# A change to a kernel

A Trainium2 kernel in raw Bass. Each change is traced through the code before it is run; then its result is given, and at the end why.

## The inputs

The reference program's inputs, by name, type and shape:

~~~text
L0_attn_x: float32 [4, 512, 128]
L0_attn_g1: float32 [128]
L0_attn_b1: float32 [128]
L0_attn_Wqkv_a: float32 [128, 384]
L0_attn_bqkv_a: float32 [384]
L0_attn_Wp_a: float32 [128, 128]
L0_attn_bp_a: float32 [128]
L0_attn_Wqkv_s: float32 [128, 384]
L0_attn_bqkv_s: float32 [384]
L0_attn_Wo_s: float32 [128, 128]
L0_attn_bo_s: float32 [128]
L0_attn_Wo: float32 [128, 128]
L0_attn_bo: float32 [128]
L0_attn_gm: float32 [128]
L0_attn_bm: float32 [128]
L0_attn_W1: float32 [128, 512]
L0_attn_b1m: float32 [512]
L0_attn_W2: float32 [512, 128]
L0_attn_b2m: float32 [128]
L0_ffn_attn_norm_w: float32 [128]
L0_ffn_ffn_norm_w: float32 [128]
L0_ffn_qkv_w: float32 [128, 1536]
L0_ffn_qkv_b: float32 [1536]
L0_ffn_proj_w: float32 [1024, 128]
L0_ffn_proj_b: float32 [128]
L0_ffn_attn_sink: float32 [16]
L0_ffn_gate_w: float32 [128, 32]
L0_ffn_gate_b: float32 [32]
L0_ffn_W_up: float32 [32, 128, 256]
L0_ffn_W_down: float32 [32, 128, 128]
~~~

## The kernel

This version passes the check below. Parts that the changes do not touch are left out, as marked.

~~~python
from contextlib import ExitStack
import concourse.bass as bass
from concourse import mybir
F32 = mybir.dt.float32
BF16 = mybir.dt.bfloat16
F16 = mybir.dt.float16
I32 = mybir.dt.int32
U32 = mybir.dt.uint32
ALU = mybir.AluOpType
ACT = mybir.ActivationFunctionType
AX = mybir.AxisListType
P = 128
D = 128
NB, SEQ = 4, 512
BPS = SEQ // P
# ... lines 16 to 21 left out
PAIRS = HEADS // 2
NE, TOPK, DFF = 32, 4, 128
TILES = NBLK * TOPK + NE
AH, AE = 16, 8
AW = AE + 1
DM = 4 * D
KDUP = 4
LIN_ONE = 1.0001
ROWS = {}
# ... lines 31 to 33 left out
    ROWS[_name] = (_at, _at + _n)
# ... lines 35 to 53 left out
def chained(eng, sem, start=0):
    count = [start]
    def link(ins):
        count[0] += 1
        ins.then_inc(sem, 1)
        eng.wait_ge(sem, count[0])
    link.count = count
# ... lines 61 to 63 left out
        row = ctx.enter_context(nc.sbuf_tensor("rows_1", [1, NROW], F32))
# ... lines 65 to 70 left out
        turned = S("setup_turned")
        spread = S("setup_spread")
        kept = S("setup_kept")
# ... lines 74 to 83 left out
        for dst, at in halves(g.w_qk):
            loads.append((dst, w["L0_ffn_qkv_w"][:, at:at + 4 * DH].rearrange("d (c e) -> d c e", e=DH)))
        qb = w["L0_ffn_qkv_b"].rearrange("(o n) -> o n", o=1)
        for dst, at in halves(qkb[:, 0]):
# ... lines 88 to 90 left out
        for dst, at in ((g.w_proj[0:DH, 0:4, :], 0), (g.w_proj[DH:P, 0:4, :], 256),
                        (g.w_proj[0:DH, 4:8, :], 512), (g.w_proj[DH:P, 4:8, :], 768)):
# ... lines 93 to 120 left out
            def _(sp):
                for dst, src in loads[0::2]:
                    sp.dma_start(dst, src).then_inc(loaded, 16)
            @block.scalar
            def _(act):
                for dst, src in loads[1::2]:
                    act.dma_start(dst, src).then_inc(loaded, 16)
            @block.gpsimd
            def _(pool):
                pool.memset(one[:, :], 1.0).then_inc(made, 1)
# ... lines 131 to 169 left out
def normalise(nc, g, S, tag, src, out, plus=None):
# ... lines 171 to 207 left out
            def _(act):
                act.wait_ge(roots, 4)
                act.activation(st.s[:, :], st.v[:, :], ACT.Sqrt).then_inc(rooted, 1)
                act.wait_ge(roots, 12)
                act.activation(st.s[:, :], st.v2[:, :], ACT.Sqrt).then_inc(rooted, 1)
def sink_attention(nc, g, S, tag):
    with ExitStack() as ctx:
        def sb(name, shape, dt=F32):
            return ctx.enter_context(nc.sbuf_tensor(f"{tag}_{name}", shape, dt))
        hn = sb("hn", [P, BPS, D])
        hT = sb("hT", [P, SEQ])
        qT = sb("qT", [P, QCH, SEQ])
        kz = sb("kz", [P, KVH, SEQ])
# ... lines 221 to 226 left out
        p_high = sb("p_high", [P, 2, 4, P], F16)
        p_low = sb("p_low", [P, 2, 4, P], F16)
# ... lines 229 to 232 left out
        yT = sb("yT", [P, QCH, P])
        scores = g.bank[0:3]
        turned = g.bank[3:5]
        av = g.bank[5:7]
        misc = g.bank[7]
        c = g.c
        ident, ident_bf = c.ident, c.ident_bf
        NP = BPS * PAIRS
# ... lines 241 to 250 left out
        p_turned, p_rounded, p_parted = S(tag + "_p_turned"), S(tag + "_p_rounded"), S(tag + "_p_parted")
        mixed, sink_sum, sinks_exp, y_ready = S(tag + "_mixed"), S(tag + "_sink_sum"), S(tag + "_sinks"), S(tag + "_y")
        y_turned, yT_ready, projected, added = S(tag + "_y_turned"), S(tag + "_yT"), S(tag + "_proj"), S(tag + "_added")
        chain, ones, zeroed = S(tag + "_chain"), S(tag + "_ones"), S(tag + "_zeroed")
        centred = S(tag + "_centred")
        qk_banks = (scores[0:2], turned)
        v_banks = (scores[2], av[0])
        NEXT_NORM, NEXT_TURN, TAIL_TURN, TAIL_PROJECT = 1, 4, 2, 4
        CHAIN = 64
        def keys(blk):
            return P if blk == 0 else 2 * P
# ... lines 262 to 272 left out
                def add_proj(b, blk):
                    dve.wait_ge(projected, b * BPS + blk + 1)
                    at = g.u[:, bass.DynSlice(b * BPS + blk, 1), :].rearrange("p o d -> p (o d)")
                    dve.tensor_tensor(at, misc[:, 0:D], at, ALU.add).then_inc(added, 1)
# ... lines 277 to 301 left out
                    def link(ins):
                        n_link[0] += 1
                        ins.then_inc(chain, 1)
                        dve.wait_ge(chain, b * CHAIN + n_link[0])
# ... lines 306 to 318 left out
                    def part_probs(n):
                        m = 2 * keys(n // PAIRS)
                        dve.wait_ge(p_rounded, b * NP + n + 1)
                        dve.tensor_tensor(p_low[:, n % 2, 0:m // P, :], turned[n % 2][:, 0:m].rearrange("p (j q) -> p j q", q=P),
                                          p_high[:, n % 2, 0:m // P, :], ALU.subtract).then_inc(p_parted, 1)
# ... lines 324 to 377 left out
                def scale_rows(b):
                    act.wait_ge(hT_turned, b + 1)
                    act.activation(hT[:, :], misc[:, :], ACT.Copy, scale=c.col("attn_w")).then_inc(hT_ready, 1)
                def copy_y(b, j):
                    act.wait_ge(y_turned, b * 2 * BPS + j + 1)
                    if j % 2 == 0 and j >= 2:
                        act.wait_ge(projected, b * BPS + j // 2)
                    act.activation(yT[:, 4 * (j % 2):4 * (j % 2) + 4, :], misc[:, :].rearrange("p (j q) -> p j q", q=P),
                                   ACT.Copy).then_inc(yT_ready, 1)
# ... lines 387 to 438 left out
                def turn_rows(b):
                    pe.wait_ge(normed, b + 1)
                    for j in range(BPS):
                        last = pe.transpose(misc[:, j * P:(j + 1) * P], hn[:, j, :], ident)
                    last.then_inc(hT_turned, 1)
# ... lines 444 to 455 left out
                def project(b, blk):
                    pe.wait_ge(yT_ready, b * 2 * BPS + 2 * blk + 2)
                    for ch in range(QCH):
                        last = pe.matmul(misc[:, 0:D], yT[:, ch, :], g.w_proj[:, ch, :], start=ch == 0, stop=ch == QCH - 1)
                    last.then_inc(projected, 1)
# ... lines 461 to 562 left out
        def sb(name, shape, dt=F32):
            return ctx.enter_context(nc.sbuf_tensor(f"{tag}_{name}", shape, dt))
        hn = sb("rms_rows", [P, NBLK, D])
# ... lines 566 to 569 left out
        at = sb("top_at_f", [P, NBLK, 8])
# ... lines 571 to 593 left out
        chain, squared, rooted = S(tag + "_r_chain"), S(tag + "_r_squared"), S(tag + "_r_sqrt")
        rows_ready, rows_out, turned, hT_ready = (S(tag + "_r_" + n) for n in ("rows", "rows_out", "turned", "hT"))
# ... lines 596 to 613 left out
            def _(sp):
                for q in range(4):
                    sp.wait_ge(rows_ready, q + 1)
                    sp.dma_start(g.rows_dram.rearrange("(i p) d -> p i d", p=P)[:, 4 * q:4 * q + 4, :],
                                 hn[:, 4 * q:4 * q + 4, :]).then_inc(rows_out, 16)
                sp.wait_ge(rows_out, 64)
# ... lines 620 to 700 left out
                link(dve.tensor_scalar(le[:, :], tile_end[:, :], c.f("cols")[:, 0:1], None, ALU.is_le))
# ... lines 702 to 726 left out
        def sb(name, shape, dt=F32):
            return ctx.enter_context(nc.sbuf_tensor(f"{tag}_{name}", shape, dt))
        idx = sb("tile_tokens", [P, U], U32)
        fence = sb("tile_fence", [1, 1])
        rows = sb("tile_rows", [P, U, D])
# ... lines 732 to 740 left out
        x_turned, x_ready, upped, silued = (S(tag + "_e_" + n) for n in ("x_turned", "x", "upped", "silu"))
# ... lines 742 to 842 left out
def combine(nc, g, S, tag, before):
    r = g.routing
    with ExitStack() as ctx:
        def sb(name, shape, dt=F32):
            return ctx.enter_context(nc.sbuf_tensor(f"{tag}_{name}", shape, dt))
        BLKS = 2
        N = BLKS * TOPK
        fetched_before = before * NBLK // BLKS * 16
        idx = sb("c_slots", [P, N], U32)
        fence = sb("c_fence", [1, 1])
        rows = sb("c_rows", [P, N, D])
        weight = sb("c_weight", [P, N])
        idx_ready, added, started = (S(tag + "_c_" + n) for n in ("idx", "added", "started"))
# ... lines 856 to 884 left out
def setup_attention(nc, g, w, S):
    with ExitStack() as ctx:
        wa = ctx.enter_context(nc.sbuf_tensor("l_wqkv_a", [P, 3 * D], F32))
        ws = ctx.enter_context(nc.sbuf_tensor("l_wqkv_s", [P, 3 * D], F32))
        rows = ctx.enter_context(nc.sbuf_tensor("l_bias_rows", [1, 4, D], F32))
        wide = ctx.enter_context(nc.sbuf_tensor("l_bias_wide", [1, 17, P], F32))
        one = ctx.enter_context(nc.sbuf_tensor("l_one", [1, 1], F32))
        loaded, chain, made, spread, kept = (S("l_setup_" + n) for n in ("loaded", "chain", "made", "spread", "kept"))
# ... lines 893 to 895 left out
        for k, (name, at) in enumerate((("L0_attn_bqkv_a", 0), ("L0_attn_bqkv_a", D), ("L0_attn_bqkv_s", 0), ("L0_attn_bqkv_s", D))):
            loads.append((rows[:, k, :], w[name][at:at + D].rearrange("(o n) -> o n", o=1)))
        with nc.Block() as block:
            @block.sync
            def _(sp):
                for dst, src in loads:
                    sp.dma_start(dst, src).then_inc(loaded, 16)
            @block.vector
            def _(dve):
# ... lines 905 to 910 left out
                for k, (src, at) in enumerate(((wa, 0), (wa, D), (ws, 0), (ws, D))):
                    for t in range(KDUP):
                        dst = g.w_dup[:, k, :].rearrange("p (h t e) -> p h t e", t=KDUP, e=AE)
                        last = dve.tensor_copy(dst[:, :, t, :], src[:, at:at + D].rearrange("p (h e) -> p h e", e=AE))
                        dst = wide[:, 4 * k:4 * k + 4, :].rearrange("p c (h t e) -> p (c h) t e", t=KDUP, e=AE)
# ... lines 916 to 918 left out
                dve.tensor_copy(g.w_tok[:, 0:D], ws[:, D:2 * D])
                dve.tensor_copy(g.w_tok[:, D:2 * D], wa[:, 2 * D:])
                link(dve.tensor_copy(g.w_tok[:, 2 * D:], ws[:, 2 * D:]))
                link(dve.tensor_tensor(g.col[:, COLS["bp_a"]:COLS["bp_a"] + 1], g.c.col("bp_a"), g.c.col("bo_s"), ALU.add))
                dve.sem_inc(made, 1)
                dve.wait_ge(spread, 1)
                link(dve.tensor_copy(g.dup_bias[:, 0:17], g.bank[0][:, 0:17]))
                dve.tensor_scalar(g.dup_bias[:, 17:34], g.dup_bias[:, 0:17], LIN_ONE - 1.0, None, ALU.add).then_inc(kept, 1)
            @block.tensor
            def _(pe):
                pe.wait_ge(made, 1)
                for k in range(17):
                    last = pe.matmul(g.bank[0][:, k:k + 1], wide[:, k, :], one[:, :], start=True, stop=True)
                last.then_inc(spread, 1)
def window_and_linear(nc, g, S):
    with ExitStack() as ctx:
        def sb(name, shape, dt=F32):
            return ctx.enter_context(nc.sbuf_tensor("l_" + name, shape, dt))
        QA, KA, QS, KS = range(4)
        NCK = 4
# ... lines 939 to 946 stand in the diff
        ktok = sb("ktok", [P, BPS, D])
        kz = sb("kz", [P, BPS, D])
        ke = sb("ke", [P, BPS, D])
        kf = sb("kf", [P, 2, D])
        va = sb("va", [P, BPS, AH, AW])
# ... lines 952 to 958 stand in the diff
        yy = sb("yy", [P, 2, 2, D])
        yT = sb("yT", [P, 2, P])
        mT = sb("mT", [P, P])
        scores, turned = g.bank[0:2], g.bank[2:4]
        lin_bank, win_out, lin_out, misc = g.bank[4:8]
        zbank = (turned[0], turned[1], lin_bank, win_out)
        tbank = (scores[0], scores[1], lin_out, misc)
        c = g.c
# ... lines 967 to 982 stand in the diff
            j, up = pr % 4, pr // 4
            return j, 2 * up, (8 * up + j, 8 * up + 4 + j)
        with nc.Block() as block:
            @block.vector
# ... lines 987 to 1024 stand in the diff
                            i = k % 2
# ... lines 1026 to 1055 stand in the diff
                            dve.wait_ge(l_mixed, b * NQ + m - 1)
                        dve.tensor_tensor(linT[:, m % 2], lin_bank[:, :].rearrange("p (h q) -> p h q", q=P),
                                          c.f("causal_t").unsqueeze(1).broadcast_to([P, 4, P]), ALU.mult).then_inc(l_masked, 1)
                    def outs(blk):
                        i = blk % 2
                        dve.wait_ge(mixed, b * NP + (blk + 1) * PAIRS)
                        if blk >= 2:
                            dve.wait_ge(y_turned, b * BPS + blk - 1)
                        a = win_out[:, 0:AH * AW].rearrange("p (h e) -> p h e", e=AW)
                        link(dve.reciprocal(den[:, 0, :], a[:, :, AE]))
                        dve.tensor_tensor(yy[:, i, 0, :].rearrange("p (h e) -> p h e", e=AE), a[:, :, 0:AE],
                                          den[:, 0, :].unsqueeze(2).broadcast_to([P, AH, AE]), ALU.mult).then_inc(w_out, 1)
                        dve.wait_ge(l_mixed, b * NQ + 4 * blk + 4)
                        a = lin_out[:, 0:AH * AW].rearrange("p (h e) -> p h e", e=AW)
                        link(dve.tensor_scalar(den[:, 1, :], a[:, :, AE], 1e-6, None, ALU.add))
# ... lines 1071 to 1121 stand in the diff
                        if n >= 2:
                            act.wait_ge(p_turned, b * NP + n - 1)
                        w = keys(blk)
                        for h in range(2):
# ... lines 1126 to 1163 stand in the diff
                            pe.wait_ge(z_used, b * 9 + k - 12 + 1)
# ... lines 1165 to 1172 stand in the diff
                        for j in range(m + 1):
# ... lines 1174 to 1184 stand in the diff
                        rows = slice(32 * j, 32 * j + 32)
                        for h in range(2):
                            last = pe.matmul(bank[:, h * w:(h + 1) * w], dup[rows, QA, ck + h, blk * P:(blk + 1) * P],
                                             dup[rows, KA, ck + h, (blk + 1) * P - w:(blk + 1) * P], start=False, stop=h == 1)
                        last.then_inc(scored, 1)
                    def turn(n):
# ... lines 1191 to 1198 stand in the diff
                                at = (h * nk + j) * P
                                last = pe.transpose(turned[n % 2][:, at:at + P], probs[:, n % 2, h, j * P:(j + 1) * P], c.ident)
# ... lines 1201 to 1220 stand in the diff
                            last = pe.matmul(lin_bank[:, ck * P:(ck + 1) * P], dup[rows, KS, ck, cols], dup[rows, QS, ck, cols],
                                             start=True, stop=True)
                        last.then_inc(l_scored, 1)
                    def lin_mix(m):
                        blk, j = divmod(m, 4)
                        pe.wait_ge(l_masked, b * NQ + m + 1)
                        if j == 0 and blk:
                            pe.wait_ge(l_out, b * BPS + blk)
                            pe.matmul(lin_out[:, 0:AH * AW], qcT[:, blk * P:(blk + 1) * P], state[:, blk - 1, :], start=True, stop=False)
                        for ck in range(4):
                            head = 4 * ck + j
                            last = pe.matmul(lin_out[:, head * AW:(head + 1) * AW], linT[:, m % 2, ck, :], vs[:, blk, head, :],
                                             start=blk == 0, stop=blk == 0 or (ck == 3 and j == 3))
                        last.then_inc(l_mixed, 1)
                    score(0)
# ... lines 1236 to 1270 stand in the diff
            return ctx.enter_context(nc.sbuf_tensor("m_" + name, shape, dt))
        NCK = DM // P
        hn = sb("hn", [P, BPS, D])
        hT = sb("hT", [P, SEQ])
        mid = sb("mid", [P, NCK, SEQ])
        c = g.c
        start, normed, turned, hT_ready, upped, gelued, downed, added, chain = (
            S("m_" + n) for n in ("start", "normed", "turned", "hT", "upped", "gelu", "downed", "added", "chain"))
        rows, ups, downs = g.bank[0], g.bank[1:5], g.bank[5:7]
        with nc.Block() as block:
            @block.vector
            def _(dve):
                dve.tensor_tensor(g.x[:, :, :], g.x[:, :, :], g.u[:, :, :], ALU.add).then_inc(start, 1)
                dve.wait_ge(start, 1)
                dve.tensor_tensor(g.x[:, :, :], g.x[:, :, :], c.row("b2m").unsqueeze(1).broadcast_to([P, NBLK, D]), ALU.add).then_inc(start, 1)
                dve.wait_ge(start, 2)
                with dve.Fori(0, NB) as b:
                    blks = bass.DynSlice(b * BPS, BPS)
                    dve.tensor_tensor(hn[:, :, :], g.u[:, blks, :],
                                      g.stat.mean[:, blks].unsqueeze(2).broadcast_to([P, BPS, D]), ALU.subtract).then_inc(chain, 1)
# ... lines 1291 to 1295 left out
                    for blk in range(BPS):
                        dve.wait_ge(downed, b * BPS + blk + 1)
                        at = g.x[:, bass.DynSlice(b * BPS + blk, 1), :].rearrange("p o d -> p (o d)")
                        dve.tensor_tensor(at, downs[blk % 2][:, 0:D], at, ALU.add).then_inc(added, 1)
            @block.scalar
            def _(act):
                with act.Fori(0, NB) as b:
                    for k in range(NCK):
                        act.wait_ge(upped, b * NCK + k + 1)
                        act.activation(mid[:, k, :], ups[k][:, :], ACT.Gelu, bias=c.col(f"b1m{k}")).then_inc(gelued, 1)
# ... lines 1306 to 1324 left out
def build(nc, w, out):
    with ExitStack() as ctx:
        g = Shared()
        def sb(name, shape, dt=F32):
            return ctx.enter_context(nc.sbuf_tensor(name, shape, dt))
        half_sems = {}
        def S(name):
            if name[:3] not in ("f1_", "f2_"):
                return ctx.enter_context(nc.semaphore(name))
            if name[3:] not in half_sems:
                half_sems[name[3:]] = ctx.enter_context(nc.semaphore("ffn_" + name[3:]))
            return half_sems[name[3:]]
# ... lines 1337 to 1346 left out
        g.dup_bias = sb("dup_bias", [P, 34])
        g.w_qs = sb("w_qs", [P, D])
        g.w_tok = sb("w_tok", [P, 3 * D])
        g.w_p = sb("w_p", [P, D])
        g.w_os = sb("w_os", [P, D])
        g.w_o = sb("w_o", [P, D])
# ... lines 1353 to 1356 left out
        g.col = sb("col", [P, NCOL])
        g.row = sb("row", [P, NROW])
        g.neg_sink = sb("neg_sink", [P, HEADS])
        g.qk_bias = sb("qk_bias", [P, 2 * NCH])
        g.bank = [ctx.enter_context(nc.psum_tensor(f"bank{i}", [P, 512], F32)) for i in range(8)]
# ... lines 1362 to 1364 left out
        st.mean, st.v, st.v2, st.s, st.t, st.r, st.rr = (
            sb("st_" + n, [P, NBLK]) for n in ("mean", "var", "var2", "root", "work", "r", "rr"))
# ... lines 1367 to 1372 left out
        g.rows_dram = nc.dram_tensor("rows", (NBLK * P, D), F32, kind="Internal").ap()
        g.y_dram = nc.dram_tensor("expert_rows", (TILES * P, D), F32, kind="Internal").ap()
        def f(name):
            a, b = CONST_F32[name]
            return g.const[:, a:b]
# ... lines 1378 to 1380 left out
        def col(name):
            return g.col[:, COLS[name]:COLS[name] + 1]
        c = g.c = Shared()
        c.ident, c.cos, c.sin = f("ident"), f("cos"), f("sin")
        c.ident_bf, c.band, c.first = h("ident"), h("band"), h("first")
        c.col, c.f, c.h = col, f, h
        c.row = lambda name: g.row[:, ROWS[name][0]:ROWS[name][1]]
# ... lines 1388 to 1395 left out
                    def _(pool):
                        for name, sem in half_sems.items():
                            if not name.startswith(("e_gathered", "c_fetched")):
                                pool.sem_clear(sem)
# ... lines 1400 to 1412 left out
            def _(sp):
                sp.dma_start(out.rearrange("b (n p) d -> p (b n) d", p=P), g.x[:, :, :]).then_inc(stored, 16)
                sp.wait_ge(stored, 16)
# ... lines 1416 to 1477 left out
~~~

## The check

Each version is built for the chip and then run in the instruction-level simulator with its race detector on. The run must end, and the outputs must be finite and agree with the reference within bounds. A version can fail by a data race, a semaphore race, a deadlock, NaN or inf, wrong values, a read of memory that it has not written, or a refusal by the build. The simulator fills memory that was never written with NaN and refuses most reads of bytes that still belong to an earlier tile.

## Change 1, to the kernel above

~~~diff
--- before.py
+++ after.py
@@ -939,8 +939,9 @@
         hn = sb("hn", [P, BPS, D])
         xT = sb("xT", [P, SEQ])
         dup = sb("dup", [P, 4, NCK, SEQ], F16)
-        whole = sb("whole", [P, 2, SEQ])
-        high = sb("high", [P, 2, SEQ], F16)
+        R = 4
+        whole = sb("whole", [P, R, SEQ])
+        high = sb("high", [P, R, SEQ], F16)
         raised = sb("raised", [P, 2, SEQ])
         floor = sb("floor", [P, 2, SEQ])
         qcT = sb("qcT", [P, SEQ])
@@ -952,7 +953,11 @@
         vs = sb("vs", [P, BPS, AH, AW])
         state = sb("state", [P, BPS - 1, AH * AW])
         probs = sb("probs", [P, 2, 2, 2 * P])
-        probsT = sb("probsT", [P, 2, 4, P])
+        va_high = sb("va_high", [P, BPS, AH, AW], F16)
+        va_low = sb("va_low", [P, BPS, AH, AW], F16)
+        p_high = sb("p_high", [P, 2, 4, P], F16)
+        p_low = sb("p_low", [P, 2, 4, P], F16)
+        fence = sb("fence", [P, 2])
         linT = sb("linT", [P, 2, 4, P])
         neg = sb("neg_max", [P, BPS, PAIRS, 2])
         den = sb("den", [P, 2, AH])
@@ -967,16 +972,31 @@
         NP, NQ, NZ, NS = BPS * PAIRS, BPS * 4, 17, 16
         ones, normed, x_turned, x_ready = (S("l_" + n) for n in ("ones", "normed", "x_turned", "x"))
         z_made, z_copied, z_used, q_made = (S("l_" + n) for n in ("z_made", "z_copied", "z_used", "q_made"))
-        high_made, dup_made = S("l_high"), S("l_dup")
+        high_made, dup_v, dup_p, fenced = (S("l_" + n) for n in ("high", "dup_v", "dup_p", "fenced"))
+        va_rounded, va_parted, centred = (S("l_" + n) for n in ("va_rounded", "va_parted", "centred"))
         t_made, t_biased, k_exped, t_ready = (S("l_" + n) for n in ("t_made", "t_biased", "k_exped", "t_ready"))
         st_made, st_ready = S("l_st_made"), S("l_st")
         scored, maxed, probed, p_turned = (S("l_" + n) for n in ("scored", "maxed", "probs", "p_turned"))
-        p_copied_a, p_copied_v, mixed = (S("l_" + n) for n in ("p_copied_a", "p_copied_v", "mixed"))
+        p_rounded, p_parted, mixed = (S("l_" + n) for n in ("p_rounded", "p_parted", "mixed"))
         l_scored, l_masked, l_mixed, l_out, w_out = (S("l_" + n) for n in ("l_scored", "l_masked", "l_mixed", "l_out", "w_out"))
         y_turned, yT_ready, m_made, m_ready, projected, added = (
             S("l_" + n) for n in ("y_turned", "yT", "m_made", "m", "projected", "added"))
         chain = S("l_chain")
-        CHAIN = 17
+        CHAIN, NLINK = 12, BPS
+        keyed = S("l_keyed")
+        NEXT_NORM, NEXT_TURN = 1, 4
+        BY_DVE = (1, 3, 5, 7)
+        def wait_split(eng, b, k):
+            n = sum(i <= k for i in BY_DVE)
+            if k in BY_DVE:
+                eng.wait_ge(dup_v, b * len(BY_DVE) + n)
+            else:
+                eng.wait_ge(dup_p, b * (NS - len(BY_DVE)) + k + 1 - n)
+        def split(eng, k):
+            kind, ck = divmod(k, NCK)
+            sign = c.f("cols")[:, 1:2] if kind in (QA, QS) else c.f("cols")[:, 2:3]
+            return eng.scalar_tensor_tensor(dup[:, kind, ck, :], high[:, k % R, :], sign, whole[:, k % R, :],
+                                            ALU.mult, ALU.add)
         def keys(blk):
             return P if blk == 0 else 2 * P
         def pair_heads(pr):
@@ -987,38 +1007,32 @@
             def _(dve):
                 dve.memset(va[:, :, :, AE:AW], 1.0).then_inc(ones, 1)
                 dve.memset(vs[:, :, :, AE:AW], 1.0).then_inc(ones, 1)
-                with dve.Fori(0, NB) as b:
-                    n_link = [0]
-                    def link(ins):
-                        n_link[0] += 1
-                        ins.then_inc(chain, 1)
-                        dve.wait_ge(chain, b * CHAIN + n_link[0])
+                def rows_norm(b):
                     blks = bass.DynSlice(b * BPS, BPS)
-                    link(dve.tensor_tensor(hn[:, :, :], g.x[:, blks, :],
-                                           g.stat.mean[:, blks].unsqueeze(2).broadcast_to([P, BPS, D]), ALU.subtract))
+                    dve.tensor_tensor(hn[:, :, :], g.x[:, blks, :],
+                                      g.stat.mean[:, blks].unsqueeze(2).broadcast_to([P, BPS, D]), ALU.subtract).then_inc(centred, 1)
+                    dve.wait_ge(centred, b + 1)
                     dve.tensor_tensor(hn[:, :, :], hn[:, :, :],
                                       g.stat.rr[:, blks].unsqueeze(2).broadcast_to([P, BPS, D]), ALU.mult).then_inc(normed, 1)
-                    def split(k):
-                        dve.wait_ge(high_made, b * NS + k + 1)
-                        if k < 2 * NCK:
-                            dve.wait_ge(z_copied, b * NZ + k + 1)
-                        kind, ck = divmod(k, NCK)
-                        sign = c.f("cols")[:, 1:2] if kind in (QA, QS) else c.f("cols")[:, 2:3]
-                        dve.scalar_tensor_tensor(dup[:, kind, ck, :], high[:, k % 2, :], sign, whole[:, k % 2, :],
-                                                 ALU.mult, ALU.add).then_inc(dup_made, 1)
-                    def token_rows(blk):
-                        dve.wait_ge(t_made, b * BPS + blk + 1)
-                        a = ROWS["bk_s"][0]
-                        bank = tbank[blk]
-                        for k, dst in ((1, va), (2, vs)):
-                            dve.tensor_tensor(dst[:, blk, :, 0:AE], bank[:, k * D:(k + 1) * D].rearrange("p (h e) -> p h e", e=AE),
-                                              g.row[:, a + k * D:a + (k + 1) * D].rearrange("p (h e) -> p h e", e=AE), ALU.add)
-                        dve.tensor_tensor(kz[:, blk, :], bank[:, 0:D], g.row[:, a:a + D], ALU.add).then_inc(t_biased, 1)
-                    def token_keys(blk):
-                        dve.wait_ge(k_exped, b * BPS + blk + 1)
-                        i = blk % 2
-                        link(dve.tensor_scalar(kf[:, i, :], kz[:, blk, :], LIN_ONE - 1.0, LIN_ONE - 1.0, ALU.add, ALU.max))
-                        dve.scalar_tensor_tensor(ktok[:, blk, :], ke[:, blk, :], 1.0, kf[:, i, :], ALU.min, ALU.add).then_inc(t_ready, 1)
+                def token_rows(b, blk):
+                    dve.wait_ge(t_made, b * BPS + blk + 1)
+                    a = ROWS["bk_s"][0]
+                    bank = tbank[blk]
+                    for k, dst in ((1, va), (2, vs)):
+                        dve.tensor_tensor(dst[:, blk, :, 0:AE], bank[:, k * D:(k + 1) * D].rearrange("p (h e) -> p h e", e=AE),
+                                          g.row[:, a + k * D:a + (k + 1) * D].rearrange("p (h e) -> p h e", e=AE), ALU.add)
+                    dve.tensor_tensor(kz[:, blk, :], bank[:, 0:D], g.row[:, a:a + D], ALU.add).then_inc(t_biased, 1)
+                def token_keys(b, blk):
+                    dve.wait_ge(k_exped, b * BPS + blk + 1)
+                    i = blk % 2
+                    dve.tensor_scalar(kf[:, i, :], kz[:, blk, :], LIN_ONE - 1.0, LIN_ONE - 1.0, ALU.add, ALU.max).then_inc(keyed, 1)
+                    dve.wait_ge(keyed, b * NLINK + blk + 1)
+                    dve.scalar_tensor_tensor(ktok[:, blk, :], ke[:, blk, :], 1.0, kf[:, i, :], ALU.min, ALU.add).then_inc(t_ready, 1)
+                def add_proj(b, blk):
+                    dve.wait_ge(projected, b * BPS + blk + 1)
+                    at = g.u[:, bass.DynSlice(b * BPS + blk, 1), :].rearrange("p o d -> p (o d)")
+                    dve.tensor_tensor(at, misc[:, 0:D], at, ALU.add).then_inc(added, 1)
+                def products(b, tail):
                     for k in range(NZ):
                         if k >= 2 * NCK:
                             dve.wait_ge(z_copied, b * NZ + k + 1)
@@ -1026,30 +1040,43 @@
                             dve.tensor_scalar(floor[:, i, :], zbank[k % 4][:, :], g.dup_bias[:, 17 + k:18 + k], LIN_ONE - 1.0,
                                               ALU.add, ALU.max).then_inc(z_used, 1)
                             dve.wait_ge(z_used, b * 9 + k - 8 + 1)
-                            dst = whole[:, i, :] if k < NS else qcT[:, :]
+                            if k < NS:
+                                wait_split(dve, b, k - R)
+                            dst = whole[:, k % R, :] if k < NS else qcT[:, :]
                             dve.scalar_tensor_tensor(dst, raised[:, i, :], 1.0, floor[:, i, :], ALU.min, ALU.add).then_inc(q_made, 1)
-                        if 1 <= k:
-                            split(k - 1)
-                        if k in (4, 5, 6, 7):
-                            token_rows(k - 4)
-                        if k in (6, 7, 8, 9):
-                            token_keys(k - 6)
+                        if k - 1 in BY_DVE:
+                            dve.wait_ge(high_made, b * NS + k)
+                            dve.wait_ge(z_copied, b * NZ + k)
+                            split(dve, k - 1).then_inc(dup_v, 1)
+                        if k == 5 and tail is not None:
+                            add_proj(tail, BPS - 1)
+                        if 5 <= k < 5 + BPS:
+                            token_rows(b, k - 5)
+                        if 7 <= k < 7 + BPS:
+                            token_keys(b, k - 7)
+                        if k == 13:
+                            dve.wait_ge(va_rounded, b + 1)
+                            dve.tensor_tensor(va_low[:, :, :, :], va[:, :, :, :], va_high[:, :, :, :], ALU.subtract).then_inc(va_parted, 1)
                     dve.wait_ge(st_made, b + 1)
                     dve.tensor_tensor(state[:, :, :], misc[:, 0:(BPS - 1) * AH * AW].rearrange("p (m n) -> p m n", n=AH * AW),
                                       c.f("blockdiag").unsqueeze(1).broadcast_to([P, BPS - 1, AH * AW]), ALU.mult).then_inc(st_ready, 1)
+                def pairs(b, last):
+                    n_link = [0]
+                    def link(ins):
+                        n_link[0] += 1
+                        ins.then_inc(chain, 1)
+                        dve.wait_ge(chain, b * CHAIN + n_link[0])
                     def row_max(n):
                         blk, pr = divmod(n, PAIRS)
                         dve.wait_ge(scored, b * NP + n + 1)
                         w = keys(blk)
                         dve.tensor_reduce(neg[:, blk, pr, :], scores[n % 2][:, 0:2 * w].rearrange("p (h k) -> p h k", h=2),
                                           AX.X, ALU.max, negate=True).then_inc(maxed, 1)
-                    def copy_probs(n):
-                        blk = n // PAIRS
-                        dve.wait_ge(p_turned, b * NP + n + 1)
-                        if n >= 2:
-                            dve.wait_ge(mixed, b * NP + n - 1)
-                        m = 2 * keys(blk)
-                        dve.tensor_copy(probsT[:, n % 2, 0:m // P, :], turned[n % 2][:, 0:m].rearrange("p (j q) -> p j q", q=P)).then_inc(p_copied_v, 1)
+                    def part_probs(n):
+                        m = 2 * keys(n // PAIRS)
+                        dve.wait_ge(p_rounded, b * NP + n + 1)
+                        dve.tensor_tensor(p_low[:, n % 2, 0:m // P, :], turned[n % 2][:, 0:m].rearrange("p (j q) -> p j q", q=P),
+                                          p_high[:, n % 2, 0:m // P, :], ALU.subtract).then_inc(p_parted, 1)
                     def causal(m):
                         dve.wait_ge(l_scored, b * NQ + m + 1)
                         if m >= 2:
@@ -1071,51 +1098,85 @@
                         link(dve.reciprocal(den[:, 1, :], den[:, 1, :]))
                         dve.tensor_tensor(yy[:, i, 1, :].rearrange("p (h e) -> p h e", e=AE), a[:, :, 0:AE],
                                           den[:, 1, :].unsqueeze(2).broadcast_to([P, AH, AE]), ALU.mult).then_inc(l_out, 1)
-                    def add_proj(blk):
-                        dve.wait_ge(projected, b * BPS + blk + 1)
-                        at = g.u[:, bass.DynSlice(b * BPS + blk, 1), :].rearrange("p o d -> p (o d)")
-                        ins = dve.tensor_tensor(at, misc[:, 0:D], at, ALU.add)
-                        ins.then_inc(added, 1)
                     row_max(0)
-                    for n in range(NP + 6):
+                    for n in range(NP + 2):
                         if n + 1 < NP:
                             row_max(n + 1)
-                        if (n - 1) % 2 == 1 and 0 <= n - 1 < NP:
-                            copy_probs(n - 1)
+                        if 0 <= n - 1 < NP:
+                            part_probs(n - 1)
                         if n < NP and n % 2 == 0:
                             causal(n // 2)
                         if n >= PAIRS + 1 and (n - PAIRS - 1) % PAIRS == 0:
                             outs((n - PAIRS - 1) // PAIRS)
                         if n >= PAIRS + 5 and (n - PAIRS - 5) % PAIRS == 0:
-                            add_proj((n - PAIRS - 5) // PAIRS)
+                            add_proj(b, (n - PAIRS - 5) // PAIRS)
+                        if n == NEXT_NORM and not last:
+                            rows_norm(b + 1)
                     assert n_link[0] == CHAIN, n_link[0]
+                rows_norm(0)
+                products(0, None)
+                with dve.Fori(0, NB - 1) as b:
+                    pairs(b, False)
+                    products(b + 1, b)
+                pairs(NB - 1, True)
+                add_proj(NB - 1, BPS - 1)
+            @block.gpsimd
+            def _(pool):
+                pool.memset(fence[:, :], 0.0).then_inc(fenced, 1)
+                pool.wait_ge(fenced, 1)
+                def splits(b):
+                    mine = [k for k in range(NS) if k not in BY_DVE]
+                    for i, k in enumerate(mine):
+                        pool.wait_ge(high_made, b * NS + k + 1)
+                        pool.tensor_tensor(fence[:, 0:1], fence[:, 1:2], fence[:, 1:2], ALU.add).then_inc(fenced, 1)
+                        if k < 2 * NCK:
+                            pool.wait_ge(z_copied, b * NZ + k + 1)
+                            pool.tensor_tensor(fence[:, 0:1], fence[:, 1:2], fence[:, 1:2], ALU.add).then_inc(fenced, 1)
+                        split(pool, k).then_inc(dup_p, 1)
+                splits(0)
+                with pool.Fori(0, NB - 1) as b:
+                    splits(b + 1)
             @block.scalar
             def _(act):
-                with act.Fori(0, NB) as b:
+                def scale_rows(b):
                     act.wait_ge(x_turned, b + 1)
                     act.activation(xT[:, :], misc[:, :], ACT.Identity, scale=c.col("g1"), bias=c.col("b1")).then_inc(x_ready, 1)
+                def copy_y(b, blk):
+                    act.wait_ge(y_turned, b * BPS + blk + 1)
+                    act.activation(yT[:, :, :], misc[:, 0:2 * P].rearrange("p (j q) -> p j q", q=P), ACT.Copy).then_inc(yT_ready, 1)
+                def copy_m(b, blk):
+                    act.wait_ge(m_made, b * BPS + blk + 1)
+                    act.activation(mT[:, :], misc[:, 0:P], ACT.Identity, bias=c.col("bp_a")).then_inc(m_ready, 1)
+                def products(b, tail):
                     for k in range(NZ):
                         act.wait_ge(z_made, b * NZ + k + 1)
                         bias = g.dup_bias[:, k:k + 1]
                         if k < 2 * NCK:
-                            if k >= 2:
-                                act.wait_ge(dup_made, b * NS + k - 1)
-                            act.activation(high[:, k % 2, :], zbank[k % 4][:, :], ACT.Identity, bias=bias).then_inc(high_made, 1)
-                            act.activation(whole[:, k % 2, :], zbank[k % 4][:, :], ACT.Identity, bias=bias).then_inc(z_copied, 1)
+                            if k >= R:
+                                wait_split(act, b, k - R)
+                            act.activation(high[:, k % R, :], zbank[k % 4][:, :], ACT.Identity, bias=bias).then_inc(high_made, 1)
+                            act.activation(whole[:, k % R, :], zbank[k % 4][:, :], ACT.Identity, bias=bias).then_inc(z_copied, 1)
                         else:
                             if k >= 10:
                                 act.wait_ge(q_made, b * 9 + k - 10 + 1)
                             act.activation(raised[:, k % 2, :], zbank[k % 4][:, :], ACT.Exp, bias=bias).then_inc(z_copied, 1)
                         if k > 2 * NCK:
                             act.wait_ge(q_made, b * 9 + k - 8)
-                            act.wait_ge(dup_made, b * NS + k - 2)
-                            act.activation(high[:, (k - 1) % 2, :], whole[:, (k - 1) % 2, :], ACT.Copy).then_inc(high_made, 1)
-                        if k in (5, 6, 7, 8):
-                            blk = k - 5
+                            wait_split(act, b, k - 1 - R)
+                            act.activation(high[:, (k - 1) % R, :], whole[:, (k - 1) % R, :], ACT.Copy).then_inc(high_made, 1)
+                        if k == 1 and tail is not None:
+                            copy_y(tail, BPS - 1)
+                        if k == 3 and tail is not None:
+                            copy_m(tail, BPS - 1)
+                        if 6 <= k < 6 + BPS:
+                            blk = k - 6
                             act.wait_ge(t_biased, b * BPS + blk + 1)
                             if blk >= 2:
                                 act.wait_ge(t_ready, b * BPS + blk - 1)
                             act.activation(ke[:, blk, :], kz[:, blk, :], ACT.Exp).then_inc(k_exped, 1)
+                        if k == 11:
+                            act.activation(va_high[:, :, :, :], va[:, :, :, :], ACT.Copy).then_inc(va_rounded, 1)
+                def pairs(b, last):
                     def exps(n):
                         blk, pr = divmod(n, PAIRS)
                         act.wait_ge(maxed, b * NP + n + 1)
@@ -1126,38 +1187,63 @@
                             last = act.activation(probs[:, n % 2, h, 0:w], scores[n % 2][:, h * w:(h + 1) * w], ACT.Exp,
                                                   bias=neg[:, blk, pr, h:h + 1])
                         last.then_inc(probed, 1)
-                    def copy_probs(n):
+                    def round_probs(n):
                         blk = n // PAIRS
                         act.wait_ge(p_turned, b * NP + n + 1)
                         if n >= 2:
                             act.wait_ge(mixed, b * NP + n - 1)
                         m = 2 * keys(blk)
-                        act.activation(probsT[:, n % 2, 0:m // P, :], turned[n % 2][:, 0:m].rearrange("p (j q) -> p j q", q=P),
-                                       ACT.Copy).then_inc(p_copied_a, 1)
-                    for n in range(NP + 6):
+                        act.activation(p_high[:, n % 2, 0:m // P, :], turned[n % 2][:, 0:m].rearrange("p (j q) -> p j q", q=P),
+                                       ACT.Copy).then_inc(p_rounded, 1)
+                    for n in range(NP + 1):
                         if n < NP:
                             exps(n)
-                        if (n - 1) % 2 == 0 and 0 <= n - 1 < NP:
-                            copy_probs(n - 1)
+                        if n >= 1:
+                            round_probs(n - 1)
                         m = n - PAIRS - 2
-                        if m >= 0 and m % PAIRS == 0:
-                            blk = m // PAIRS
-                            act.wait_ge(y_turned, b * BPS + blk + 1)
-                            act.activation(yT[:, :, :], misc[:, 0:2 * P].rearrange("p (j q) -> p j q", q=P), ACT.Copy).then_inc(yT_ready, 1)
-                        if m >= 0 and m % PAIRS == 1:
-                            blk = m // PAIRS
-                            act.wait_ge(m_made, b * BPS + blk + 1)
-                            act.activation(mT[:, :], misc[:, 0:P], ACT.Identity, bias=c.col("bp_a")).then_inc(m_ready, 1)
+                        if n < NP and m >= 0 and m % PAIRS == 0:
+                            copy_y(b, m // PAIRS)
+                        if n < NP and m >= 0 and m % PAIRS == 1:
+                            copy_m(b, m // PAIRS)
+                        if n == NEXT_TURN + 1 and not last:
+                            scale_rows(b + 1)
+                scale_rows(0)
+                products(0, None)
+                with act.Fori(0, NB - 1) as b:
+                    pairs(b, False)
+                    products(b + 1, b)
+                pairs(NB - 1, True)
+                copy_y(NB - 1, BPS - 1)
+                copy_m(NB - 1, BPS - 1)
             @block.tensor
             def _(pe):
                 pe.wait_ge(ones, 2)
-                with pe.Fori(0, NB) as b:
+                def turn_rows(b):
                     pe.wait_ge(normed, b + 1)
                     for j in range(BPS):
                         last = pe.transpose(misc[:, j * P:(j + 1) * P], hn[:, j, :], c.ident)
                     last.then_inc(x_turned, 1)
+                def turn_y(b, blk):
+                    pe.wait_ge(l_out, b * BPS + blk + 1)
+                    if blk:
+                        pe.wait_ge(added, b * BPS + blk)
+                    for q in range(2):
+                        last = pe.transpose(misc[:, q * P:(q + 1) * P], yy[:, blk % 2, q, :], c.ident)
+                    last.then_inc(y_turned, 1)
+                def merge(b, blk):
+                    pe.wait_ge(yT_ready, b * BPS + blk + 1)
+                    pe.matmul(misc[:, 0:P], g.w_p[:, :], yT[:, 0, :], start=True, stop=False)
+                    pe.matmul(misc[:, 0:P], g.w_os[:, :], yT[:, 1, :], start=False, stop=True).then_inc(m_made, 1)
+                def project(b, blk):
+                    pe.wait_ge(m_ready, b * BPS + blk + 1)
+                    pe.matmul(misc[:, 0:D], mT[:, :], g.w_o[:, :], start=True, stop=True).then_inc(projected, 1)
+                def products(b, tail):
                     pe.wait_ge(x_ready, b + 1)
                     for k in range(NZ):
+                        if tail is not None and k == 0:
+                            pe.wait_ge(p_parted, tail * NP + NP)
+                        if tail is not None and k == 2:
+                            pe.wait_ge(l_masked, tail * NQ + NQ)
                         if 4 <= k < 12:
                             pe.wait_ge(z_copied, b * NZ + k - 3)
                         elif k >= 12:
@@ -1165,8 +1251,17 @@
                         kind, ck = divmod(k, NCK)
                         lhs = g.w_dup[:, kind, ck * P:(ck + 1) * P] if k < NS else g.w_qs[:, :]
                         pe.matmul(zbank[k % 4][:, :], lhs, xT[:, :], start=True, stop=True).then_inc(z_made, 1)
-                        if k in (2, 3, 4, 5):
-                            blk = k - 2
+                        if tail is not None:
+                            if k == 1:
+                                turn_y(tail, BPS - 1)
+                            if k == 3:
+                                merge(tail, BPS - 1)
+                            if k == 4:
+                                project(tail, BPS - 1)
+                            if k == 6:
+                                pe.wait_ge(added, tail * BPS + BPS)
+                        if 3 <= k < 3 + BPS:
+                            blk = k - 3
                             pe.matmul(tbank[blk][:, 0:3 * D], xT[:, blk * P:(blk + 1) * P], g.w_tok[:, :], start=True, stop=True).then_inc(t_made, 1)
                     pe.wait_ge(t_ready, b * BPS + BPS)
                     for m in range(BPS - 1):
@@ -1174,11 +1269,13 @@
                             last = pe.matmul(misc[:, m * AH * AW:(m + 1) * AH * AW], ktok[:, j, :],
                                              vs[:, j].rearrange("p h e -> p (h e)"), start=j == 0, stop=j == m)
                     last.then_inc(st_made, 1)
+                def pairs(b, is_last):
                     def score(n):
                         blk, pr = divmod(n, PAIRS)
                         j, ck, _ = pair_heads(pr)
                         if n == 0:
-                            pe.wait_ge(dup_made, b * NS + NS)
+                            wait_split(pe, b, 2 * NCK - 1)
+                            wait_split(pe, b, 2 * NCK - 2)
                         w = keys(blk)
                         bank = scores[n % 2]
                         pe.matmul(bank[:, 0:2 * w], c.ident_bf, c.first if blk == 0 else c.h("band_x"), start=True, stop=False)
@@ -1191,8 +1288,7 @@
                         blk = n // PAIRS
                         pe.wait_ge(probed, b * NP + n + 1)
                         if n >= 2:
-                            s = (p_copied_a, p_copied_v)[n % 2]
-                            pe.wait_ge(s, b * NP // 2 + n // 2)
+                            pe.wait_ge(p_parted, b * NP + n - 1)
                         nk = keys(blk) // P
                         for h in range(2):
                             for j in range(nk):
@@ -1201,20 +1297,25 @@
                         last.then_inc(p_turned, 1)
                     def mix(n):
                         blk, pr = divmod(n, PAIRS)
-                        s = (p_copied_a, p_copied_v)[n % 2]
-                        pe.wait_ge(s, b * NP // 2 + n // 2 + 1)
+                        pe.wait_ge(p_parted, b * NP + n + 1)
+                        if n == 0:
+                            pe.wait_ge(va_parted, b + 1)
                         if pr == 0 and blk:
                             pe.wait_ge(w_out, b * BPS + blk)
                         nk = keys(blk) // P
                         for h, head in enumerate(pair_heads(pr)[2]):
                             for j in range(nk):
-                                last = pe.matmul(win_out[:, head * AW:(head + 1) * AW], probsT[:, n % 2, h * nk + j, :],
-                                                 va[:, blk - nk + 1 + j, head, :], start=j == 0, stop=j == nk - 1)
+                                at = (slice(None), blk - nk + 1 + j, head, slice(None))
+                                for i, (p, vv) in enumerate(((p_high, va_low), (p_low, va_high), (p_high, va_high))):
+                                    last = pe.matmul(win_out[:, head * AW:(head + 1) * AW], p[:, n % 2, h * nk + j, :], vv[at],
+                                                     start=j == 0 and i == 0, stop=j == nk - 1 and i == 2)
                         last.then_inc(mixed, 1)
                     def lin_score(m):
                         blk, j = divmod(m, 4)
                         if m >= 1:
                             pe.wait_ge(l_masked, b * NQ + m)
+                        else:
+                            wait_split(pe, b, NS - 1)
                         rows = slice(32 * j, 32 * j + 32)
                         cols = slice(blk * P, (blk + 1) * P)
                         for ck in range(4):
@@ -1236,35 +1337,38 @@
                     score(1)
                     pe.wait_ge(st_ready, b + 1)
                     pe.wait_ge(q_made, b * 9 + 9)
-                    for n in range(NP + 6):
+                    for n in range(NP + 1):
                         if n < NP:
                             turn(n)
                         if n + 2 < NP:
                             score(n + 2)
                         if n < NP and n % 2 == 0:
                             lin_score(n // 2)
-                        if 1 <= n <= NP:
+                        if n >= 1:
                             mix(n - 1)
-                        if 1 <= n <= NP and n % 2 == 1:
+                        if n >= 1 and n % 2 == 1:
                             lin_mix(n // 2)
+                        if n == NEXT_TURN and not is_last:
+                            turn_rows(b + 1)
                         m = n - PAIRS - 1
-                        if m >= 0 and m // PAIRS < BPS:
-                            blk = m // PAIRS
+                        if m >= 0 and n < NP:
+                            if m == 0 and not is_last:
+                                pe.wait_ge(x_ready, b + 2)
                             if m % PAIRS == 0:
-                                pe.wait_ge(l_out, b * BPS + blk + 1)
-                                if blk:
-                                    pe.wait_ge(added, b * BPS + blk)
-                                for q in range(2):
-                                    last = pe.transpose(misc[:, q * P:(q + 1) * P], yy[:, blk % 2, q, :], c.ident)
-                                last.then_inc(y_turned, 1)
+                                turn_y(b, m // PAIRS)
                             if m % PAIRS == 1:
-                                pe.wait_ge(yT_ready, b * BPS + blk + 1)
-                                pe.matmul(misc[:, 0:P], g.w_p[:, :], yT[:, 0, :], start=True, stop=False)
-                                pe.matmul(misc[:, 0:P], g.w_os[:, :], yT[:, 1, :], start=False, stop=True).then_inc(m_made, 1)
+                                merge(b, m // PAIRS)
                             if m % PAIRS == 2:
-                                pe.wait_ge(m_ready, b * BPS + blk + 1)
-                                pe.matmul(misc[:, 0:D], mT[:, :], g.w_o[:, :], start=True, stop=True).then_inc(projected, 1)
-                    pe.wait_ge(added, b * BPS + BPS)
+                                project(b, m // PAIRS)
+                turn_rows(0)
+                products(0, None)
+                with pe.Fori(0, NB - 1) as b:
+                    pairs(b, False)
+                    products(b + 1, b)
+                pairs(NB - 1, True)
+                turn_y(NB - 1, BPS - 1)
+                merge(NB - 1, BPS - 1)
+                project(NB - 1, BPS - 1)
 def mlp(nc, g, S):
     with ExitStack() as ctx:
         def sb(name, shape, dt=F32):
~~~

### Trace

1. Hunks in order.
 - Buffers: `whole` and `high` go from 2 to `R = 4` slots. `probsT` gives way to `p_high`/`p_low` (F16), and `va_high`, `va_low`, `fence` are new.
 - Semaphores: `dup_made` becomes `dup_v`/`dup_p`. `p_copied_a`/`p_copied_v` become `p_rounded`/`p_parted`. New are `fenced`, `va_rounded`, `va_parted`, `centred`, `keyed`. `CHAIN` goes from 17 to 12.
 - VectorE: becomes `rows_norm`, `products`, `pairs`, software-pipelined over b.
 - GpSimd: a new program makes 12 of the 16 splits per b.
 - ScalarE: same restructuring, with `round_probs` and `va_high`.
 - TensorE: `products(b + 1, b)` finishes block 3 of b. `mix` uses three fp16 products.

2. Space. `whole` grows 4096 bytes, `high` 2048, the `va` halves 2304, and `p_high`+`p_low` equal the old `probsT`. About 8.4 KiB per partition is added. The phase's own buffers come to about 73 KiB, and the full total cannot be formed from the printed lines. The semaphore total (256 on the core, six more here) cannot be formed either.

3. Does `CHAIN` match? Only `outs` still calls `link`, three times: two reciprocals and one add. `outs` runs at n = 9, 17, 25, 33, and `range(NP + 2)` ends at 33 since `PAIRS` is 8 and `NP` 32. 4 × 3 = 12; the assertion holds. `add_proj` runs at 13, 21, 29; block 3 comes at k == 5 of the next products, or after the loop.

4. `wait_split` counts. k = 4: n = 2, so `dup_p` ≥ 12b + 3, which is splits 0, 2, 4. k = 7: `dup_v` ≥ 4b + 4. k = 15: 12b + 12. Each semaphore has one incrementing engine, in issue order. The smallest argument is 0, at ScalarE k = 4.

5. Ring of four. ScalarE at k = 4 writes slot 0 after split 0. VectorE at k = 8 writes `whole[0]` after `wait_split(dve, b, 4)`. ScalarE at k = 9 writes `high[0]` after `q_made` 9b + 1 and split 4. At k = 16, `high[3]` follows split 11. At the next b, k = 0..3 have no wait; the last readers are splits 12..15. TensorE waited for split 15 in `lin_score(0)`, and ScalarE then waited on `p_turned` 32, issued after it. Ordered.

6. Could a split for b+1 overwrite `dup` while `pairs(b)` reads it? Every split waits for `high_made` of b+1, which ScalarE makes after `round_probs(31)`. That waited for `turn(31)`, which follows `score(31)` and `lin_score(15)`. The Trainium skill's TensorE page has MATMULs finishing in program order, so the reads are over. Readers: `score(0)` waits splits 6 and 7, covering all of kinds QA and KA; `lin_score(0)` waits 15, and kinds KS and QS are all on GpSimd.

7. GpSimd operands. `split(pool, k)` reads `high`, a [P, 1] column and `whole`, and writes `dup`: all SBUF, as GpSimd needs. For k < 8 it waits both `high_made` and `z_copied`; for k ≥ 8, `high_made` follows ScalarE's wait on `q_made`, so `whole` is covered. The fence reads column 1, set by a memset that was waited for, and writes column 0. Nobody reads column 0, and each core rewrites only its own partitions in its own order. That this engine accepts `scalar_tensor_tensor` is not stated by the Trainium skill; the form itself is the one VectorE had.

8. PSUM banks in `products(b + 1, b)`. z0 and z1 go to banks 2 and 3 after `p_parted` 32, so `round_probs` and `part_probs` have read. z2 goes to bank 4 after `l_masked` 16. z3 goes to bank 5 after `turn_y` at k = 1 waited `l_out`, which follows `outs(3)`'s reads of banks 5 and 6. Token rows: banks 0 and 1 at k = 3, 4 (last `exps` precedes `p_rounded` 32), bank 6 at k = 5, and bank 7 at k = 6 after `pe.wait_ge(added, tail * BPS + BPS)`. All have a closing wait.

9. Does that tail deadlock? TensorE: z0, z1, `turn_y`, z2, z3, `merge`, z4, `project`. ScalarE: k = 0, 1, `copy_y`, 2, 3, `copy_m`. `merge` needs `copy_y`, which needs `turn_y`; `project` needs `copy_m` after k = 3, needing z3 and `merge`. VectorE before `add_proj` does splits 1 and 3 only, needing ScalarE k = 3. TensorE k = 6 waits `added`, given at VectorE k = 5. No cycle.

10. Middle of the products. ScalarE k = 6 needs `t_biased` 1 (VectorE k = 5); k = 8 needs `t_ready` 1 (VectorE k = 7, needing `k_exped` 1); k = 9 needs `t_ready` 2 (VectorE k = 8, needing `z_copied` 9, issued before ScalarE's own wait). VectorE k = 13 needs `va_rounded` from ScalarE k = 11. The trips advance.

11. `va_high` at k = 11 reads all of `va`; ScalarE waited `t_biased` 4 at k = 9, and VectorE's increment sits on the op after the `va` and `vs` writes, on a strict FIFO engine. The ones column was set before. `va_low`'s own read of `va` is covered through `va_rounded`. Old readers in `mix(31)` precede z11 and z13 on TensorE. `mix(0)` waits `va_parted`.

12. Probability buffers. `round_probs(n)` waits `mixed` n − 1, freeing the slot of n − 2; `part_probs` follows `p_rounded`; `turn(n)` waits `p_parted` n − 1. `score(n + 2)` follows `turn(n)`'s wait on `probed`. In `mix` the start flag is only on j == 0, i == 0; each head finishes its group before the next clears bits, so finished data stays. Dropping low × low is negligible.

13. `misc` in `pairs(b)`: `st_ready` precedes `turn_rows(b + 1)` at n = 4, `scale_rows` reads at ScalarE n = 5, and `pe.wait_ge(x_ready, b + 2)` precedes `turn_y` at n = 9. TensorE waits there for `l_out` 1; VectorE n = 9 needs `mixed` 8 (n = 8), `l_mixed` 4 (n = 7) and `p_rounded` 9, all earlier. `xT` is rewritten after all z and token products of b.

14. Removed waits: `copy_probs`' two semaphores are replaced by `p_parted`; the final wait on `added` moved to k == 6. On the last b, `turn_y`, `merge`, `project`, `copy_y`, `copy_m` and `add_proj` run in matching order.

15. No fault is found in the printed lines. The riskiest new access is GpSimd's write to `dup`, closed by `high_made` for reuse and by `wait_split(pe, b, 2 * NCK - 2)` and `wait_split(pe, b, NS - 1)` for the readers. What remains is a refusal of the GpSimd operation or a resource limit. The forecast is a pass.

Verdict before the run: it passes the check (chance of passing: 77 in 100).

### Result

The version was refused by the build.

~~~text
ValueError: I-7594: Engine Pool is invalid for TensorScalarPtr instruction. Must be DVE. A scalar_tensor_tensor runs only on the Vector engine (DVE), and the compiler refuses the program. Use nc.vector.scalar_tensor_tensor
  line 1123, in window_and_linear: @block.gpsimd
  line 1136, in _: splits(0)
  line 1135, in splits: split(pool, k).then_inc(dup_p, 1)
  line 998, in split: return eng.scalar_tensor_tensor(dup[:, kind, ck, :], high[:, k % R, :], sign, whole[:, k % R, :],
~~~

## Trying a fix

The message says that engine Pool is invalid for `TensorScalarPtr`: a `scalar_tensor_tensor` runs only on the Vector engine. Change 1 gave `split` an `eng` argument, and `split(pool, k)` in `splits(0)` hands it GpSimd for twelve of the sixteen k, so the build stops at the first of them. Steps 7 and 15 left this open. A repair can form `high * sign + whole` on GpSimd by accepted operations. Two `tensor_tensor` do it, the [P, 1] sign broadcast along the free dimension: a product into an F32 buffer, then the add into `dup`. The add reads the product, so it must wait for it; the next product must wait for the add. VectorE's own `split(dve, k - 1)` is legal and stays. No other printed GpSimd compute has this form.

~~~diff
--- before.py
+++ after.py
@@ -959,4 +959,5 @@
         p_low = sb("p_low", [P, 2, 4, P], F16)
         fence = sb("fence", [P, 2])
+        signed = sb("signed", [P, SEQ])
         linT = sb("linT", [P, 2, 4, P])
         neg = sb("neg_max", [P, BPS, PAIRS, 2])
@@ -1127,11 +1128,22 @@
                 def splits(b):
                     mine = [k for k in range(NS) if k not in BY_DVE]
+                    per = 2 * len(mine) + sum(k < 2 * NCK for k in mine)
+                    n = 1
                     for i, k in enumerate(mine):
                         pool.wait_ge(high_made, b * NS + k + 1)
                         pool.tensor_tensor(fence[:, 0:1], fence[:, 1:2], fence[:, 1:2], ALU.add).then_inc(fenced, 1)
+                        n += 1
                         if k < 2 * NCK:
                             pool.wait_ge(z_copied, b * NZ + k + 1)
                             pool.tensor_tensor(fence[:, 0:1], fence[:, 1:2], fence[:, 1:2], ALU.add).then_inc(fenced, 1)
-                        split(pool, k).then_inc(dup_p, 1)
+                            n += 1
+                        kind, ck = divmod(k, NCK)
+                        sign = c.f("cols")[:, 1:2] if kind in (QA, QS) else c.f("cols")[:, 2:3]
+                        pool.tensor_tensor(signed[:, :], high[:, k % R, :], sign.broadcast_to([P, SEQ]), ALU.mult).then_inc(fenced, 1)
+                        n += 1
+                        pool.wait_ge(fenced, b * per + n)
+                        pool.tensor_tensor(dup[:, kind, ck, :], signed[:, :], whole[:, k % R, :], ALU.add).then_inc(dup_p, 1)
+                        pool.wait_ge(dup_p, b * len(mine) + i + 1)
+                    assert n == per + 1, n
                 splits(0)
                 with pool.Fori(0, NB - 1) as b:
~~~

GpSimd now issues only memset and `tensor_tensor`. Each b adds 12 products and 16 fence writes to `fenced`, 28 in all after the memset's 1, which matches `per`; `dup_p` keeps its 12 per b, so the other engines' waits stand. The product is kept in F32 and rounding to F16 happens once, as before. New risks are 2048 bytes per partition with an unknown total, and GpSimd taking mixed F16 and F32 inputs with a broadcast. Semaphores do not grow. A pass is likelier than not. Chance of passing: 74 in 100.

The patched version failed with a data race.

~~~text
RaceCondition: Single-core race (core 0)
WRITE(l_fence) without proper synchronization with prior op WRITE(l_fence) which is Pool instruction #299, but this WRITE is only synchronized with Pool instructions through #298.
Prior Instruction I-7591 :  PL TensorTensor wait:S[l_high]>=1 out=[dt.float32@l_fence_set:[[2, 128], [1, 1]]] in=[dt.float32@l_fence_set+1:[[2, 128], [1, 1]], dt.float32@l_fence_set+1:[[2, 128], [1, 1]]] op=AluOpType.add  update:S[l_fenced]++1
Current Instruction I-7593 :  PL TensorTensor wait:S[l_z_copied]>=1 out=[dt.float32@l_fence_set:[[2, 128], [1, 1]]] in=[dt.float32@l_fence_set+1:[[2, 128], [1, 1]], dt.float32@l_fence_set+1:[[2, 128], [1, 1]]] op=AluOpType.add  update:S[l_fenced]++1
~~~

### A second try, on top of the first

The run shows the first fault gone: the Pool program builds, and a race that the refusal hid now shows. Both sides of the message are fence lines of `splits`: I-7591, behind `l_high` >= 1, and I-7593, behind `l_z_copied` >= 1, both write `fence[:, 0:1]`. For k = 0, `fenced` holds 1 from the memset and becomes 2 through the first fence write, but nothing waits for 2 before the second. The wait on `z_copied` is fed by ScalarE and says nothing of Pool. Change 1 wrote the pair unwaited; the first try counted both but waited only after the product, which closes the gap to the next k and leaves this one. A repair can wait between the two: `b * per + n` after the first counted write.

~~~diff
--- before.py
+++ after.py
@@ -1135,4 +1135,5 @@
                         n += 1
                         if k < 2 * NCK:
+                            pool.wait_ge(fenced, b * per + n)
                             pool.wait_ge(z_copied, b * NZ + k + 1)
                             pool.tensor_tensor(fence[:, 0:1], fence[:, 1:2], fence[:, 1:2], ALU.add).then_inc(fenced, 1)
~~~

For k = 0 the new wait asks `fenced` >= 2, the memset and the first fence write, so the second write is ordered; for the other k below 8, n has counted every earlier increment likewise. From one k to the next the wait after the product already covers both writes. The wait counts Pool's own past increments, so it cannot deadlock. Left over is a race between other engines, or a value error, that this one hid. Chance of passing: 77 in 100.

The patched version passed the check.

The patched version was not run on a chip. Both faults are cured for the check: GpSimd keeps its 12 splits per b, at the price of a second operation each and a 2048-byte buffer per partition. The closing wait on `dup_p` may be more order than needed; "the next product must wait for the add" was never tested without it. The wait that the second try adds only quiets the check: both fence writes cover the same partitions, each core makes them in its own order, both store the same zero, and nobody reads column 0. The refusal is cured by the first try, which replaces the operation.

## Why change 1 failed

The rule that decides the refusal comes from the message: this instruction runs only on the Vector engine. Before the change, `split` was issued on `dve` alone, and that protected it.

The second fault rests on another rule: the race detector does not take two GpSimd writes of the same bytes as ordered by the program alone. The later write needs a wait that covers the earlier one, or an explicit drain between the two. Before the change these fence lines did not exist. The wait on `fenced` between them supplies it, and the wait after each product orders the next k's fence write.

On a chip. The build refuses this version, so no program exists and nothing reaches a chip.

The trace in hindsight. Step 7 reached the deciding line and passed it. It checked that every operand of `split(pool, k)` lies in SBUF, then fell back on "the form itself is the one VectorE had". Legality on one engine was thus let stand for another, and step 15 kept it as a leftover risk under a forecast of a pass.

The printed code gave a warning: in the failing version every other `scalar_tensor_tensor` is on `dve`, and the `eng` parameter is new. The Trainium skill's GPSIMD Engine Reference names `tensor_tensor`, `memset`, `tensor_copy` and `iota` for this engine. That made acceptance an open question, not the rule itself.

The same step also passed the second fault. "Nobody reads column 0, and each core rewrites only its own partitions in its own order" shows that no value depends on the fence writes, but names no wait between them, and the check wanted one. Step 15 is wrong in the same way: it finds no fault in the printed lines and lists as remaining only a refusal or a resource limit, while the unwaited pair of fence writes stood in those lines.

A small slip: step 2's items, with `fence`, come to 8,456 bytes, about 8.3 KiB, not 8.4. The step's six extra semaphores recount correctly. The ordering steps were first put to the simulator with the tries.

To carry over. When a helper that issued on VectorE gains an engine argument and is called for GpSimd, check that the instruction itself is allowed on that engine, apart from where its operands lie; `scalar_tensor_tensor` is VectorE only, while a two-input `tensor_tensor` built there. Then look for two GpSimd writes of the same bytes with no wait between them that covers the earlier one, and no explicit drain: the race detector reports them even where nobody reads the bytes.
